# A change to a kernel

A Trainium2 kernel in raw Bass. Each change is traced through the code before it is run; then its result is given, and at the end why.

## The inputs

From the reference program:

~~~python
kernel_name = 'mk_xattn_seq_d2_seqx_r4_06a0a1'
~~~

The reference program's inputs, by name, type and shape:

~~~text
x: float32 [8, 100, 512]
ctx_2048: float32 [8, 361, 512]
mask_BxS2_bf1: bool [8, 361]
L0_xattn_ln1_scale: float32 [512]
L0_xattn_ln1_offset: float32 [512]
L0_xattn_wq1: float32 [512, 2048]
L0_xattn_bq1: float32 [2048]
L0_xattn_wk1: float32 [512, 2048]
L0_xattn_bk1: float32 [2048]
L0_xattn_wv1: float32 [512, 2048]
L0_xattn_bv1: float32 [2048]
L0_xattn_wo1: float32 [2048, 512]
L0_xattn_bo1: float32 [512]
L0_xattn_bias_k1: float32 [1, 1, 16, 128]
L0_xattn_bias_v1: float32 [1, 1, 16, 128]
L0_xattn_ln2_scale: float32 [512]
L0_xattn_ln2_offset: float32 [512]
L0_xattn_wq2: float32 [512, 2048]
L0_xattn_bq2: float32 [2048]
L0_xattn_wk2: float32 [512, 2048]
L0_xattn_bk2: float32 [2048]
L0_xattn_wv2: float32 [512, 2048]
L0_xattn_bv2: float32 [2048]
L0_xattn_wo2: float32 [2048, 512]
L0_xattn_bo2: float32 [512]
L0_xattn_bias_k2: float32 [1, 1, 16, 128]
L0_xattn_bias_v2: float32 [1, 1, 16, 128]
L0_xattn_ln_mlp_scale: float32 [512]
L0_xattn_ln_mlp_offset: float32 [512]
L0_xattn_w_fc1: float32 [512, 2048]
L0_xattn_b_fc1: float32 [2048]
L0_xattn_w_fc2: float32 [2048, 512]
L0_xattn_b_fc2: float32 [512]
L1_xattn_ln1_w: float32 [512]
L1_xattn_ln1_b: float32 [512]
L1_xattn_q_w: float32 [512, 512]
L1_xattn_q_b: float32 [512]
L1_xattn_k_w: float32 [512, 512]
L1_xattn_k_b: float32 [512]
L1_xattn_v_w: float32 [512, 512]
L1_xattn_v_b: float32 [512]
L1_xattn_cproj_w: float32 [512, 512]
L1_xattn_cproj_b: float32 [512]
L1_xattn_ln2_w: float32 [512]
L1_xattn_ln2_b: float32 [512]
L1_xattn_fc_w: float32 [512, 2048]
L1_xattn_fc_b: float32 [2048]
L1_xattn_proj_w: float32 [2048, 512]
L1_xattn_proj_b: float32 [512]
~~~

## The kernel

This version passes the check below. Parts that the changes do not touch are left out, as marked.

~~~python
import itertools
from contextlib import ExitStack
import concourse.bass as bass
from concourse import mybir
ALU = mybir.AluOpType
ACT = mybir.ActivationFunctionType
F32 = mybir.dt.float32
F32R = mybir.dt.float32r
U8 = mybir.dt.uint8
P = 128
BATCH, LQ, LK, D = 8, 100, 361, 512
NB = BATCH // 2
ROWS = NB * LQ
# ... lines 14 to 29 left out
NG = 12
# ... lines 31 to 34 left out
PB = 3
# ... lines 36 to 52 left out
def column_table():
    at, n = {}, 0
    for name, rows in COLUMNS:
        at[name] = n
        n += rows
    return at
def stage_of(G):
    return (G // 3) % 2, (G // 3) // 2
def heads(G):
    return GROUP_HEADS[G % 3] if 0 <= G < NG else 0
# ... lines 63 to 73 left out
TILES = [(G, b, j) for G in range(NG) for b in range(NB) for j in range(tiles_of(G))]
TILE = {tile: n for n, tile in enumerate(TILES)}
UNITS = [(G, b, c, k) for G in range(NG) for b in range(NB) for c in range(DC) for k in range(passes(G))]
UNIT = {unit: n for n, unit in enumerate(UNITS)}
NT, NU = len(TILES), len(UNITS)
NH = sum(heads(G) for G in range(NG))
def last_tile(G, b=NB - 1):
    return TILE[G, b, tiles_of(G) - 1] + 1
def last_unit(G, b=NB - 1, c=DC - 1):
    return UNIT[G, b, c, passes(G) - 1] + 1
def projections(G):
    now, before = heads(G), heads(G - 1)
    items = []
    extra = 0
    for h in range(now):
        items.append(("q", G, h))
        if h >= 2:
            items.append(("e", G, extra))
            extra += 1
    if before:
        items.append(("v", G - 1, 0))
    while extra < now:
        items.append(("e", G, extra))
        extra += 1
    for s in range(max(now, before)):
        if s + 1 < before:
            items.append(("v", G - 1, s + 1))
        if s < now:
            items.append(("k", G, s))
        if s < before:
            items.append(("o", G - 1, s))
    return items
PROJ = [projections(G) for G in range(NG + 1)]
PROJ_OUT = []
for items_ in PROJ:
    for kind_, G_, h_ in items_:
        if kind_ in "qv":
            PROJ_OUT.append((kind_, G_, h_, 0))
        elif kind_ == "k":
            PROJ_OUT += [(kind_, G_, h_, c_) for c_ in range(DC)]
PROJ_AT = {key: n for n, key in enumerate(PROJ_OUT)}
PROJ_HIGH = list(itertools.accumulate(key[0] != "v" for key in PROJ_OUT))
HEAD_AT = {("v", G, h): sum(heads(g) for g in range(G)) + h for G in range(NG) for h in range(heads(G))}
def proj_after(G):
    return sum(len([1 for key in PROJ_OUT if key[:2] in (("q", g), ("k", g), ("v", g - 1))]) for g in range(G + 1))
def sum_step(G, b, c, k):
    n = tiles_of(G)
    return n * (b + 1) + LAG + (c if n == 4 else [0, 0, 1, 1, 2, 2, 3, 4][2 * c + k])
def group_steps(G):
    return sum_step(G, NB - 1, DC - 1, passes(G) - 1) + 1
def sums_at(G, i):
    return [(b, c, k) for b in range(NB) for c in range(DC) for k in range(passes(G)) if sum_step(G, b, c, k) == i]
def natural_step(G, b, c):
    return sum_step(G, b - 1, c, passes(G) - 1) + 2
def naturals_at(G, i):
# ... lines 129 to 139 left out
def job_list():
    jobs = [(-1, n, item) for n, item in enumerate(item for items in PROJ for item in items if item[0] != "e")]
    def add(due, *key):
        jobs.append((due, len(jobs), key))
# ... lines 144 to 165 left out
FIRST_JOB = [sum(len([1 for item in items if item[0] != "e"]) for items in PROJ[:G]) for G in range(NG + 2)]
# ... lines 167 to 170 left out
    return key[0] in "ko" or key[0] == "b" and key[1] % NF > 0 or key[0] == "a" and key[1] % NF > 2
# ... lines 172 to 177 left out
def build(nc, T, out):
# ... lines 179 to 186 left out
    p_dram = nc.dram_tensor("p_rows", [NB * NG, BROWS], F32, kind="Internal").ap()
    e_dram = nc.dram_tensor("e_rows", [NG, 2, NB * BROWS], F32, kind="Internal").ap()
    q_dram = nc.dram_tensor("q_parts", [BATCH, P, 2, 4, LQ], F32, kind="Internal").ap()
    with ExitStack() as ctx:
        place = {"next": 16512}
        def sb(name, shape, dt, at=None, skip=0):
            size = 4 if dt != U8 else 1
            for s in shape[1:]:
                size *= s
            if at is None:
                where = place["next"]
                place["next"] += (size + 31) // 32 * 32
            else:
                where = at + skip
            place[name] = where
            assert where + size <= 229344, (name, where + size)
# ... lines 203 to 218 left out
        p0_col = sb("p0_col", [P, 20], F32)
# ... lines 220 to 225 left out
        nmax, denom, rden, eps = stat[:, 0:4], stat[:, 4:8], stat[:, 8:12], stat[:, 12:13]
# ... lines 227 to 232 left out
        HT = [hT0, hT1]
        ln_q = [sb("ln_q0", [P, DC, ROWS], F32, place["hT"]), sb("ln_q1", [P, DC, ROWS], F32, place["pT"], 19200)]
        ln_c = [sb("ln_c0", [P, DC, ROWS], F32, place["hT"], 4 * DC * ROWS),
                sb("ln_c1", [P, DC, ROWS], F32, place["pT"], 19200 + 4 * DC * ROWS)]
        part = [sb("part0", [P, MB, 2, ROWS], F32R, place["pT"]),
                sb("part1", [P, MB, 2, ROWS], F32R, place["QU"], 25600)]
        gtmp = [sb("gtmp0", [P, MB, ROWS], F32, place["pT"], 8 * MB * ROWS),
                sb("gtmp1", [P, MB, ROWS], F32, place["QU"])]
        w1 = sb("w1", [P, 4, 2, D], F32R, place["ctxN"] - 4096)
        w1_raw = sb("w1_raw", [P, 4, 2, D], F32, place["ctxN"] - 4096)
        mask_u8 = sb("mask_u8", [P, 2, 364], U8, place["p0_all"], 3200)
        q3 = sb("q3", [3 * HD1, 2, HG, 4 * LQ], F32R, place["QU"])
        k3 = sb("k3", [3 * HD1, 2, HG, LT], F32R, place["QU"], 12800)
        v1 = sb("v1", [P, 2, 2, TC * D], F32R, place["QU"], 25600)
        kw = sb("kw", [P, 4, 2, D], F32R, place["QU"], 50176)
        kw_raw = sb("kw_raw", [P, 4, 2, D], F32, place["QU"], 50176)
        kT = sb("kT", [P, 2, 2, LT], F32R, place["QU"], 66560)
        pT1 = sb("pT1", [P, 2, 2, TC * ROWS], F32R, place["pT"])
        prob1 = sb("prob1", [P, PB, PW], F32, place["prob"])
        mask_off = sb("mask_off", [P, 2, LT], F32, place["e_rows"])
# ... lines 253 to 259 stand in the diff
        ACC = [2, 3, 4, 7]
        UP_BANK = [[0, 1, 6], [0, 1, 5]]
        K1_BANK, X1_BANK, A1_BANK = 0, 1, 6
        T1_BANK = [4, 7]
        class S:
            pass
        def sem(name):
            return ctx.enter_context(nc.semaphore(name))
        S.cols_in = sem("cols_in")
        S.ident_cleared = sem("ident_cleared")
        S.ident_ready = sem("ident_ready")
        S.mean_ready = sem("mean_ready")
        S.prob_cleared = sem("prob_cleared")
        S.strip_cleared = sem("strip_cleared")
        S.extra_a = sem("extra_a")
        S.extra_ready = sem("extra_ready")
        S.eps_ready = sem("eps_ready")
        S.w_hi = sem("w_hi")
        S.wb_hi = sem("wb_hi")
        S.w_ready = sem("w_ready")
        S.proj_mm = sem("proj_mm")
        S.proj_hi = sem("proj_hi")
        S.proj_done = sem("proj_done")
        S.e_mm = sem("e_mm")
        S.e_copied = sem("e_copied")
        S.e_out = sem("e_out")
        S.e_in = sem("e_in")
        S.e_ready = sem("e_ready")
        S.e_put = sem("e_put")
        S.oc_mm = sem("oc_mm")
        S.s_mm = sem("s_mm")
        S.t_mm = sem("t_mm")
        S.u_mm = sem("u_mm")
        S.o_mm = sem("o_mm")
        S.nm_ready = sem("nm_ready")
        S.exp_ready = sem("exp_ready")
        S.rden_ready = sem("rden_ready")
        S.p_ready = sem("p_ready")
        S.pt_hi = sem("pt_hi")
        S.pt_lo = sem("pt_lo")
        S.p0_copied = sem("p0_copied")
        S.u_hi = sem("u_hi")
        S.u_lo = sem("u_lo")
        S.v_hi = sem("v_hi")
        S.v_lo = sem("v_lo")
        S.x_add = sem("x_add")
        S.ln_sum = sem("ln_sum")
        S.ln_mean = sem("ln_mean")
        S.ln_cent = sem("ln_cent")
        S.ln_sq = sem("ln_sq")
        S.ln_ss = sem("ln_ss")
        S.ln_var = sem("ln_var")
        S.ln_std = sem("ln_std")
        S.ln_rstd = sem("ln_rstd")
        S.ln_cs = sem("ln_cs")
        S.ln_y = sem("ln_y")
        S.ln_hi = sem("ln_hi")
        S.ln_lo = sem("ln_lo")
        S.up_mm = sem("up_mm")
        S.dn_mm = sem("dn_mm")
        S.m_mm = sem("m_mm")
        S.m_gelu = sem("m_gelu")
        S.m_hi = sem("m_hi")
        S.m_lo = sem("m_lo")
        S.m_add = sem("m_add")
        S.q1_mm = sem("q1_mm")
        S.q1_hi = sem("q1_hi")
        S.q1_lo = sem("q1_lo")
        S.mask_a = sem("mask_a")
        S.mask_ready = sem("mask_ready")
        S.k1_mm = sem("k1_mm")
        S.k1_hi = sem("k1_hi")
        S.k1_lo = sem("k1_lo")
        S.v1_mm = sem("v1_mm")
        S.v1_hi = sem("v1_hi")
        S.v1_lo = sem("v1_lo")
        S.s1_mm = sem("s1_mm")
        S.nm1_ready = sem("nm1_ready")
        S.exp1_ready = sem("exp1_ready")
        S.rden1_ready = sem("rden1_ready")
        S.p1_ready = sem("p1_ready")
        S.p1_act = sem("p1_act")
        S.t1_mm = sem("t1_mm")
        S.pt1_hi = sem("pt1_hi")
        S.pt1_lo = sem("pt1_lo")
        S.a_mm = sem("a_mm")
        S.y_hi = sem("y_hi")
        S.y_lo = sem("y_lo")
        S.at_in = sem("at_in")
        S.k1_out = [sem(f"k1_out{k}") for k in range(2)]
        S.k3_in = [sem(f"k3_in{k}") for k in range(2)]
        S.k1w_in = sem("k1w_in")
        S.k1w_hi = sem("k1w_hi")
        S.k1w_lo = sem("k1w_lo")
        S.v1w_in = sem("v1w_in")
        S.v1w_hi = sem("v1w_hi")
        S.v1w_lo = sem("v1w_lo")
        S.c_mm = sem("c_mm")
        S.c_add = sem("c_add")
        S.cT_hi = sem("cT_hi")
        S.cT_lo = sem("cT_lo")
        S.cN_hi = sem("cN_hi")
        S.cN_lo = sem("cN_lo")
        S.cN_last = sem("cN_last")
        S.x0_in = [sem(f"x0_in{k}") for k in range(2)]
        S.table_a = sem("table_a")
        S.x_in = [sem(f"x_in{k}") for k in range(2)]
        S.w_in = [sem(f"w_in{k}") for k in range(STAGE)]
        S.ctxT_in = [sem(f"ctxT_in{k}") for k in range(2)]
        S.ctx_saved = [sem(f"ctx_saved{k}") for k in range(2)]
        S.ctxN_in = [sem(f"ctxN_in{k}") for k in range(DC)]
        S.p0_out = [sem(f"p0_out{b}") for b in range(NB)]
        S.p0_in = [sem(f"p0_in{b}") for b in range(NB)]
        S.mask_in = [sem(f"mask_in{k}") for k in range(2)]
        S.qs_out = [sem(f"qs_out{k}") for k in range(2)]
        S.qm_in = [sem(f"qm_in{k}") for k in range(2)]
        S.out_saved = [sem(f"out_saved{k}") for k in range(2)]
# ... lines 377 to 386 left out
        def released(key):
            kind = key[0]
            if kind in "qv":
                return S.proj_mm, PROJ_AT[kind, key[1], key[2], 0] + 1
            if kind == "k":
                return S.proj_mm, PROJ_AT[kind, key[1], key[2], DC - 1] + 1
# ... lines 393 to 401 left out
        def source_of(key):
            kind = key[0]
            if kind in "qkvo":
                return T["w" + kind][stage_of(key[1])[1], first_head(key[1]) + key[2]]
            if kind in "ab":
                return T["f" + kind][key[1] // NF, key[1] % FF]
            return T[kind][key[-1]]
        def hT_c(hT, p_, c):
            return hT[:, p_, c * ROWS:(c + 1) * ROWS]
        def x_c(half, c):
            return xT[:, half, c * ROWS:(c + 1) * ROWS]
        def by_batch(t):
            return t.rearrange("p (b n) -> p b n", b=NB)
        def qu_head(p_, c, h):
            return by_batch(QU[:, p_, c])[:, :, h * LQ:(h + 1) * LQ]
        def q_head(p_, h):
            return by_batch(qT[:, p_])[:, :, h * LQ:(h + 1) * LQ]
        def tile_columns(G, b, j):
            return b * BROWS + j * tile_rows(G), b * BROWS + (j + 1) * tile_rows(G)
        def extra_strip(G, h):
            layer, n = stage_of(G)[1], 2 * MAXH
# ... lines 423 to 429 stand in the diff
            return bank[T_BANK[n % 2]][:, 0:TC * tile_rows(TILES[n][0])].rearrange("p (t n) -> p t n", t=TC)
        def sum_bank(G, b, c, k):
            first, last = pass_columns(G, k)
            return bank[U_BANK[UNIT[G, b, c, k] % 2]][:, 0:last - first]
        def sum_part(G, b, c, k, p_):
            first, last = pass_columns(G, k)
            return QU[:, p_, c, b * BROWS + first:b * BROWS + last]
        def v_slot(G, h):
            return HEAD_AT["v", G, h] % 2
        def p_rows(t, h):
            return t.rearrange("p (t n) -> p t n", t=TC)[:, :, h * LQ:(h + 1) * LQ]
        def turned(bank_):
            return bank_[:, 0:TC * LQ].rearrange("p (t n) -> p t n", t=TC)
        def head_col(name, G, h):
            layer = stage_of(G)[1]
            k = col[f"L0_xattn_{name}{layer + 1}"] + first_head(G) + h
            return cols[:, k:k + 1]
        def col_c(name, c):
            return cols[:, col[name] + c:col[name] + c + 1]
        def ctxT_c(i, c, t0=0, t1=LT):
            return [ctxT[:, i % 2, p_, c * LT + t0:c * LT + t1] for p_ in range(2)]
# ... lines 451 to 488 left out
        def ln_bank(li):
            if 1 <= li <= 4:
                return bank[N_BANK][:, 0:ROWS]
            return bank[{7: X1_BANK, 8: X1_BANK, 9: CPROJ_BANK[1]}.get(li, M_BANK)][:, 0:ROWS]
        def q1_bank(Q):
            return bank[[6, 5, 1, 6][Q] if Q < 4 else X1_BANK][:, 0:ROWS]
        def up_bank(f):
            return bank[UP_BANK[f // NF][f % NF % MB]][:, 0:ROWS]
# ... lines 497 to 500 left out
        def v1_bank(b, t):
            return bank[[5, 6, 1][t] if b == 0 else 5]
# ... lines 503 to 509 left out
        def _(sp):
# ... lines 511 to 517 left out
            def save_ctxT(i):
                sp.wait_ge(S.cT_lo, 2 * SAVED.index(i) + 2)
                for p_ in range(2):
                    sp.dma_start(c_dram[batch_of(i), :, p_], f32(ctxT[:, i % 2, p_, :])).then_inc(S.ctx_saved[i % 2], 16)
            def load_ctxT(i):
                if i >= 2:
                    before = i - 2
                    if before < NB * NG:
                        sp.wait_ge(S.s_mm, last_tile(before // NB, before % NB))
                        if before in SAVED:
                            sp.wait_ge(S.ctx_saved[before % 2], 32 * (SAVED.index(before) // 2 + 1))
                    else:
                        sp.wait_ge(S.k1_mm, 4 * (before - NB * NG) + 4)
                        sp.wait_ge(S.v1_mm, TC * (before - NB * NG) + TC)
                if loaded_raw(i):
                    sp.dma_start(ctxT_raw[:, i % 2, 1, :], T["ctx"][batch_of(i), :, NAT:NAT + TRA])\
                        .then_inc(S.ctxT_in[i % 2], 16)
                    return
                batch = batch_of(i) if i < NB * NG else i - NB * NG
                sp.wait_ge(S.ctx_saved[batch % 2], 32 * (batch // 2 + 1))
                for p_ in range(2):
                    sp.dma_start(f32(ctxT[:, i % 2, p_, :]), c_dram[batch, :, p_]).then_inc(S.ctxT_in[i % 2], 16)
            def load_ctxN(G, b, c):
                if b:
                    sp.wait_ge(S.u_mm, last_unit(G, b - 1, c))
                elif G:
# ... lines 544 to 546 left out
            def save_p0(G, b):
                size, n = tile_rows(G), tiles_of(G)
                sp.wait_ge(S.p0_copied, last_tile(G, b))
                sp.dma_start(p_dram[NB * G + b, 0:size * n].rearrange("(j r) -> r j", r=size),
                             p0_col[0:size, b * n:(b + 1) * n], allow_slow_non_contiguous=True).then_inc(S.p0_out[b], 16)
            def spread_p0(G, b):
                sp.wait_ge(S.p0_out[b], 16 * (G + 1))
                if G >= 1:
                    sp.wait_ge(S.proj_done, PROJ_AT["v", G - 1, heads(G - 1) - 1, 0] + 1)
                width = heads(G) * LQ
                sp.dma_start(p0_all[:, b, 0:width], p_dram[NB * G + b:NB * G + b + 1, 0:width]
                             .broadcast_to([P, width])).then_inc(S.p0_in[b], 16)
            def save_e(G):
                n = heads(G)
                sp.wait_ge(S.e_copied, G + 1)
# ... lines 562 to 565 left out
            def load_e(G):
                size = tile_rows(G)
# ... lines 568 to 570 left out
                for k in range(2):
                    sp.dma_start(e_part[0:size, k, 0:NB * tiles_of(G)],
                                 e_dram[G, k, 0:heads(G) * ROWS].rearrange("(t r) -> r t", r=size),
# ... lines 574 to 614 left out
            def load_values_weight():
                sp.wait_ge(S.proj_done, len(PROJ_OUT))
# ... lines 617 to 623 left out
                    sp.dma_start(kw_raw[:, j, 1, :], T["1k"][j]).then_inc(S.k1w_in, 16)
            def load_mask(b):
                if b < 2:
                    sp.wait_ge(S.proj_done, len(PROJ_OUT))
                else:
                    sp.wait_ge(S.mask_ready, b - 1)
                sp.dma_start(mask_u8[0:LQ, b % 2, 0:LK], T["mask"][b:b + 1, :].broadcast_to([LQ, LK]))\
                    .then_inc(S.mask_in[b % 2], 16)
            def save_out(half, c):
                sp.wait_ge(S.m_add, DC * (2 + half) + c + 1)
                sp.dma_start(out[half, :, c * ROWS:(c + 1) * ROWS], x_c(half, c)).then_inc(S.out_saved[half], 16)
            for k in range(2):
                a = slice(2 * k * ROWS, (2 * k + 2) * ROWS)
                sp.dma_start(xT[:, 0, a], T["x"][0, :, a]).then_inc(S.x0_in[k], 16)
            load_jobs(1)
            sp.dma_start(cols[:], T["cols"]).then_inc(S.cols_in, 16)
            load_jobs(STAGE)
            load_ctxT(0)
            load_jobs(STAGE + 2)
            load_ctxT(1)
            load_jobs(STAGE + MS)
            for c in range(DC):
                load_ctxN(0, 0, c)
# ... lines 647 to 652 stand in the diff
                        load_e(G)
                    if G == 0 and j == 5:
                        sp.dma_start(xT[:, 1], T["x"][1]).then_inc(S.x_in[1], 16)
                if G == NG:
                    break
                n = tiles_of(G)
                for i in range(group_steps(G)):
                    if G in RAW_GROUPS and i in (0, 1):
                        save_ctxT(NB * G + i)
# ... lines 662 to 677 stand in the diff
                load_jobs(jobs_due(T_MLP[0] + F - 1) + STAGE)
                if F in (4, 5):
                    load_mask(F - 4)
                if F == 5:
                    load_values_weight()
                if F == 7:
                    load_keys_weight()
            save_q(0)
            save_k(1)
            load_k(0)
            save_q(1)
            load_jobs(jobs_due(T_MLP[0] + NF) + STAGE)
            save_q(2)
            save_q(3)
            load_q(0)
            load_q(1)
            for s in range(NS + BEHIND):
                if s - 1 - S_Q1 in range(4):
                    save_q(4 + s - 1 - S_Q1)
                if s + 1 < NS:
                    load_k(s + 1)
# ... lines 699 to 709 left out
                if s % 4 == 1 and s // 4 + 2 < BATCH:
                    load_ctxT(NB * NG + s // 4 + 2)
# ... lines 712 to 721 left out
        def _(pool):
# ... lines 723 to 726 left out
            def place_free(key):
# ... lines 728 to 730 left out
                elif kind == "1c" and key[1] == 1:
                    pool.wait_ge(S.v1_mm, BATCH * TC)
                elif M_AT[key] >= MS:
                    pool.wait_ge(*released(IN_M[M_AT[key] - MS]))
            def split(j):
# ... lines 736 to 741 left out
                else:
                    place_free(key)
                    nc.gpsimd.tensor_scalar(hi, src, 1.0, 1.0, ALU.mult, ALU.mult).then_inc(S.w_hi, 1)
                    pool.wait_ge(S.w_hi, POOL_HIGH[j])
                nc.gpsimd.tensor_tensor(lo, src, f32(hi), ALU.subtract).then_inc(S.w_ready, 1)
            def convert_mask(b):
                if b < 2:
                    pool.wait_ge(S.proj_done, len(PROJ_OUT))
# ... lines 750 to 753 left out
                nc.gpsimd.tensor_scalar(mask, mask_u8[0:LQ, b % 2, 0:LK], 1.0, 1.0, ALU.mult, ALU.mult)\
                    .then_inc(S.mask_a, 1)
                pool.wait_ge(S.mask_a, b + 1)
                nc.gpsimd.tensor_scalar(mask, mask, -1.0, FMAX, ALU.add, ALU.mult).then_inc(S.mask_ready, 1)
# ... lines 758 to 776 left out
            def norm_scale(li):
                k = norm_buffer(li)
                pool.wait_ge(S.ln_rstd, 2 * li + 2)
                for c in range(DC):
                    y = ln_c[k][:, c, :]
                    pool.wait_ge(S.ln_cs, DC * BY_POOL.index(li) + c + 1)
                    nc.gpsimd.tensor_tensor(y, y, lnb[:, 1, :], ALU.mult).then_inc(S.ln_y, 1)
# ... lines 784 to 789 left out
            for G in range(NG + 1):
                for j in range(FIRST_JOB[G], FIRST_JOB[G + 1]):
                    split(j + MS)
                if G == NG:
# ... lines 794 to 796 left out
                for i in range(group_steps(G)):
# ... lines 798 to 813 left out
            for j in range(FIRST_JOB[NG + 1] + MS, len(JOBS)):
# ... lines 815 to 819 left out
        def _(pe):
            def split_mms(dst, parts_l, parts_r, first, last):
                order = [(0, 0), (0, 1), (1, 0)]
                for k, (a, b) in enumerate(order):
                    mm = pe.matmul(dst, parts_l[a], parts_r[b], start=first and k == 0,
# ... lines 825 to 828 left out
            def norm_ready(li):
                pe.wait_ge(S.ln_hi, DC * li + DC)
                pe.wait_ge(S.ln_lo, DC * li + DC)
            def first_mean():
                for c in range(DC):
                    pe.wait_ge(S.x0_in[c // 2], 16)
                    mm = pe.matmul(bank[M_BANK][:, 0:ROWS], mean_w[:], x_c(0, c), start=c == 0, stop=c == DC - 1)
                mm.then_inc(S.ln_mean, 1)
            def first_var():
                for c in range(DC):
                    pe.wait_ge(S.ln_sq, c + 1)
                    mm = pe.matmul(bank[T_BANK[0]][:, 0:ROWS], mean_w[:], ln_q[0][:, c, :], start=c == 0, stop=c == DC - 1)
                mm.then_inc(S.ln_var, 1)
            def norm_mean(li):
                pe.wait_ge(S.ln_sum, 3 * li)
                pe.matmul(ln_bank(li), mean_w[:], lnb[:, 0, :], start=True, stop=True)\
                    .then_inc(S.ln_mean, 1)
            def norm_var(li):
                pe.wait_ge(S.ln_ss, 3 * li)
                pe.wait_ge(S.ln_cent, DC * li + DC)
                pe.matmul(ln_bank(li), mean_w[:], lnb[:, 1, :], start=True, stop=True)\
# ... lines 850 to 857 stand in the diff
                if h == 0 and G:
                    pe.wait_ge(S.nm_ready, last_tile(G - 1))
                    if G % 3 == 0:
                        norm_ready(G // 3)
                        pe.wait_ge(S.ln_std, G // 3 + 1)
                proj_bank_free(("q", G, h, 0))
                for c in range(DC):
                    if G == 0 and h == 0:
                        pe.wait_ge(S.ln_hi, c + 1)
                        pe.wait_ge(S.ln_lo, c + 1)
                    mm = split_mms(proj_bank(("q", G, h, 0)), w_cols(key, c), [hT_c(hT0, 0, c), hT_c(hT0, 1, c)],
                                   c == 0, c == DC - 1)
                mm.then_inc(S.proj_mm, 1)
            def fold(G, h):
                key = ("k", G, h)
                tile_ready(key)
                pe.wait_ge(S.proj_done, PROJ_AT["q", G, h, 0] + 1)
                for c in range(DC):
                    proj_bank_free(("k", G, h, c))
                    split_mms(proj_bank(("k", G, h, c)), w_cols(key, c), [q_head(p_, h) for p_ in range(2)],
                              True, True).then_inc(S.proj_mm, 1)
# ... lines 879 to 884 stand in the diff
                                   start=h == 0 and p_ == 0, stop=h == heads(G) - 1 and p_ == 1)
                if h == heads(G) - 1:
                    mm.then_inc(S.e_mm, 1)
            def logits(n):
                G, b, j = TILES[n]
                i = NB * G + b
                if j == 0:
                    if loaded_raw(i):
                        pe.wait_ge(S.cT_lo, 2 * SAVED.index(i) + 2)
                    else:
                        pe.wait_ge(*context_in(i))
                if b == 0:
# ... lines 897 to 903 stand in the diff
                                   ctxT_c(i, c), c == 0, c == DC - 1)
                mm.then_inc(S.s_mm, 1)
            def turn(n):
                G, b, j = TILES[n]
                size = tile_rows(G)
                pe.wait_ge(S.p_ready, n + 1)
                if n >= 2:
                    pe.wait_ge(S.pt_lo, n - 1)
                if G and b == 0 and j < 2:
                    pe.wait_ge(S.x_add, DC * (G - 1) + 1 + j)
                for t in range(TC):
                    mm = pe.transpose(bank[T_BANK[n % 2]][:, t * size:(t + 1) * size],
                                      prob[0:size, n % PB, t * P:(t + 1) * P], ident[0:size, 0:size])
                mm.then_inc(S.t_mm, 1)
            def value_sums(G, b, c, k):
                un = UNIT[G, b, c, k]
                first, last = pass_columns(G, k)
                if c == 0 and k == 0:
                    pe.wait_ge(S.pt_lo, last_tile(G, b))
                if k == 0:
                    if b < NB - 1:
# ... lines 925 to 930 left out
                    pe.wait_ge(S.x_add, DC * G)
                for t in range(TC):
                    K = TK[t]
                    mm = split_mms(sum_bank(G, b, c, k), [ctxN[0:K, c, p_, t * P:(t + 1) * P] for p_ in range(2)],
                                   [pT[0:K, b % 2, p_, t * BROWS + first:t * BROWS + last] for p_ in range(2)],
                                   t == 0, t == TC - 1)
                mm.then_inc(S.u_mm, 1)
            def values(G, h):
                key = ("v", G, h)
                tile_ready(key)
                if h == 0:
                    pe.wait_ge(S.u_lo, last_unit(G))
                proj_bank_free(("v", G, h, 0))
                for c in range(DC):
                    mm = split_mms(proj_bank(("v", G, h, 0)), w_cols(key, c), [qu_head(p_, c, h) for p_ in range(2)],
                                   c == 0, c == DC - 1)
                mm.then_inc(S.proj_mm, 1)
            def project(G, h):
                key = ("o", G, h)
                tile_ready(key)
                last = h == heads(G) - 1
# ... lines 952 to 957 stand in the diff
                    if last and c < DC - 1:
                        mm.then_inc(S.oc_mm, 1)
                mm.then_inc(S.o_mm, 1)
            def up(f):
                key = ("a", f)
                tile_ready(key)
                if f < 2:
                    pe.wait_ge(S.proj_done, len(PROJ_OUT))
                elif f == NF:
                    pe.wait_ge(S.k1_lo, NS)
                elif f == NF + 1:
                    pe.wait_ge(S.ln_std, 9)
                elif f == 2:
                    pe.wait_ge(S.x_add, DC * NG - 1)
                elif f == NF + 2:
                    pe.wait_ge(S.v1_lo, BATCH * TC)
                else:
                    pe.wait_ge(S.m_gelu, f - MB + 1)
                li = {0: 4, FF: 5, 2 * FF: 8, 3 * FF: 9}
                if f in li:
                    norm_ready(li[f])
# ... lines 979 to 983 left out
            def down(f):
# ... lines 985 to 988 left out
                if f == 0:
                    pe.wait_ge(S.proj_done, len(PROJ_OUT))
                    pe.wait_ge(S.x_add, DC * NG)
                elif f == NF:
                    pe.wait_ge(S.nm1_ready, NU1)
                    pe.wait_ge(S.pt1_lo, NU1)
                elif f % FF == 0:
                    pe.wait_ge(S.m_add, DC * (f // FF))
                for c in range(DC):
                    mm = split_mms(bank[ACC[c]][:, 0:ROWS], w_cols(key, c), gelu_parts(f),
# ... lines 999 to 1015 left out
            def values1(b, t, chunks):
                i = NB * NG + b
                if chunks[0] == 0:
# ... lines 1019 to 1022 left out
                    elif b == 0:
# ... lines 1024 to 1032 left out
            def keys1(s, chunks):
                b, j = divmod(s, 4)
                i = NB * NG + b
# ... lines 1036 to 1045 left out
                for c in chunks:
                    w = [kw[:, j, p_, c * P:(c + 1) * P] for p_ in range(2)]
                    mm = split_mms(bank[K1_BANK][:, 0:LT], w, ctxT_c(i, c), c == 0, c == DC - 1)
                if c == DC - 1:
                    mm.then_inc(S.k1_mm, 1)
            def logits1(u):
# ... lines 1052 to 1061 left out
                pe.matmul(bank[2 + u % 2][0:LQ, 0:LT], q3[:, b % 2, i, j * LQ:(j + 1) * LQ], k3[:, s % 2, i, :],
                          start=True, stop=True).then_inc(S.s1_mm, 1)
            def turn1(u):
# ... lines 1065 to 1070 left out
                for t in range(TC):
                    mm = pe.transpose(bank[T1_BANK[u % 2]][:, t * LQ:(t + 1) * LQ], prob1[0:LQ, u % PB, t * P:(t + 1) * P],
                                      ident[0:LQ, 0:LQ])
                mm.then_inc(S.t1_mm, 1)
            def value_sums1(s, t):
# ... lines 1076 to 1084 left out
                mm = split_mms(bank[A1_BANK][:, 0:ROWS],
# ... lines 1086 to 1090 left out
            def project1(half, c):
# ... lines 1092 to 1101 left out
                for j in range(4):
                    mm = split_mms(bank[CPROJ_BANK[half]][:, 0:ROWS], w_cols(("1c", half, j), c),
# ... lines 1104 to 1109 left out
            for G in range(NG + 1):
                for kind, g, h in PROJ[G]:
                    if G == NG and (kind, h) == ("o", MAXH - 1):
# ... lines 1113 to 1115 left out
                    elif kind == "k":
                        fold(g, h)
                    elif kind == "e":
                        extra_logits(g, h)
                    elif kind == "v":
# ... lines 1121 to 1123 left out
                if G == NG:
# ... lines 1125 to 1127 left out
                for i in range(group_steps(G)):
                    if i < n:
                        logits(TILE[G, 0, 0] + i)
                    if LAG <= i < n + LAG:
                        turn(TILE[G, 0, 0] + i - LAG)
# ... lines 1133 to 1138 left out
            def mlp_steps(m):
                for F in range(NF):
                    if F + 2 < NF:
                        up(NF * m + F + 2)
                    elif m == 0 and F == NF - 2:
                        keys1(0, range(DC))
                    elif m == 0:
# ... lines 1146 to 1192 left out
        def _(act):
# ... lines 1194 to 1206 left out
            def norm_std(li):
                act.wait_ge(S.ln_var, li + 1)
                nc.scalar.activation(lnb[:, 0, :], ln_bank(li) if li else bank[T_BANK[0]][:, 0:ROWS], ACT.Sqrt, bias=eps)\
# ... lines 1210 to 1215 left out
            def query_high(G, h):
                act.wait_ge(S.proj_mm, PROJ_AT["q", G, h, 0] + 1)
                high(q_head(0, h), by_batch(proj_bank(("q", G, h, 0))), head_col("bq", G, h)).then_inc(S.proj_hi, 1)
            def fold_high(G, h, c):
                act.wait_ge(S.proj_mm, PROJ_AT["k", G, h, c] + 1)
# ... lines 1221 to 1225 left out
            def extra_copy(G):
# ... lines 1227 to 1229 left out
                high(e_rows[0:2 * MAXH, :], bank[E_BANK][0:2 * MAXH, 0:ROWS]).then_inc(S.e_copied, 1)
            def exponent(n):
                act.wait_ge(S.nm_ready, n + 1)
                size = tile_rows(TILES[n][0])
                x, k = prob[0:size, n % PB, 0:LT], n % PB
                nc.scalar.activation(x, x, ACT.Exp, scale=-1.0, bias=nmax[0:size, k:k + 1],
                                     accum_out=denom[0:size, k:k + 1]).then_inc(S.exp_ready, 1)
# ... lines 1237 to 1239 left out
            def value_high(G, h):
                act.wait_ge(S.proj_done, PROJ_AT["v", G, h, 0] + 1)
# ... lines 1242 to 1245 left out
            def gelu_high(f):
# ... lines 1247 to 1250 left out
                elif f == NF:
# ... lines 1252 to 1279 left out
            def key1_high(s):
# ... lines 1281 to 1283 left out
                high(kT[:, s % 2, 0, :], bank[K1_BANK][:, 0:LT], col_c("L1_xattn_k_b", s % 4)).then_inc(S.k1_hi, 1)
            def turned1_high(u):
                s, i = divmod(u, HG)
                act.wait_ge(S.t1_mm, u + 1)
                high(p_rows(pT1[:, s % 2, 0, :], i), turned(bank[T1_BANK[u % 2]])).then_inc(S.pt1_hi, 1)
# ... lines 1289 to 1293 left out
            def normalise1(u):
                act.wait_ge(S.rden1_ready, u + 1)
                x, k = prob1[0:LQ, u % PB, 0:LK], u % PB
                nc.scalar.activation(x, x, ACT.Identity, scale=rden[0:LQ, k:k + 1]).then_inc(S.p1_act, 1)
            def value_sum1_high(s):
# ... lines 1299 to 1303 left out
                high(heads_out[:, 0, :], bank[A1_BANK][:, 0:ROWS], col_c("L1_xattn_v_b", s % 4)).then_inc(S.y_hi, 1)
# ... lines 1305 to 1328 left out
            for G in range(NG + 1):
                j = FIRST_JOB[G]
                for kind, g, h in PROJ[G]:
                    if G == NG and (kind, h) == ("o", MAXH - 1):
# ... lines 1333 to 1335 left out
                    elif kind == "k":
                        for c in range(DC):
                            fold_high(g, h, c)
                    elif kind == "v":
# ... lines 1340 to 1346 left out
                    k = j - FIRST_JOB[G]
                    if G < NG and k in (5, 6, 7, 8):
# ... lines 1349 to 1352 left out
                if G == NG:
# ... lines 1354 to 1356 left out
                for i in range(group_steps(G)):
                    if LAG <= i < n + LAG:
                        turned_high(TILE[G, 0, 0] + i - LAG)
                    if i < n:
                        exponent(TILE[G, 0, 0] + i)
# ... lines 1362 to 1375 left out
            def mlp_steps(m):
                for F in range(NF):
# ... lines 1378 to 1381 left out
                    elif m == 0 and F == NF - 2:
                        tile_high(("b", NF * m + F + 1))
                        key1_high(0)
                    elif m == 0:
# ... lines 1386 to 1450 left out
        def _(dve):
# ... lines 1452 to 1493 left out
            def norm_scale(li, chunks=range(DC)):
                k = norm_buffer(li)
                dve.wait_ge(S.ln_rstd, 2 * li + 2)
                for c in chunks:
                    y = ln_c[k][:, c, :]
                    nc.vector.scalar_tensor_tensor(out=y, in0=y, scalar=col_c(norm_cols(li)[0], c),
                                                   in1=lnb[:, 1, :], op0=ALU.mult, op1=ALU.mult).then_inc(S.ln_y, 1)
            def norm_low(li, chunks=range(DC)):
                k = norm_buffer(li)
                for c in chunks:
                    dve.wait_ge(S.ln_hi, DC * li + c + 1)
                    low(hT_c(HT[k], 1, c), ln_c[k][:, c, :], col_c(norm_cols(li)[1], c), hT_c(HT[k], 0, c))\
                        .then_inc(S.ln_lo, 1)
            def query_low(G, h):
                key = ("q", G, h, 0)
                dve.wait_ge(S.proj_hi, PROJ_HIGH[PROJ_AT[key]])
                low(q_head(1, h), by_batch(proj_bank(key)), head_col("bq", G, h), q_head(0, h)).then_inc(S.proj_done, 1)
            def fold_low(G, h, c):
                key = ("k", G, h, c)
                dve.wait_ge(S.proj_hi, PROJ_HIGH[PROJ_AT[key]])
                rest(qu_head(1, c, h), by_batch(proj_bank(key)), qu_head(0, c, h)).then_inc(S.proj_done, 1)
            def extra_add(G):
                n, size = NB * tiles_of(G), tile_rows(G)
                dve.wait_ge(S.e_in, 32 * (G + 1))
                nc.vector.tensor_tensor(e_col[0:size, 0:n], e_part[0:size, 0, 0:n], e_part[0:size, 1, 0:n], ALU.add)\
                    .then_inc(S.e_ready, 1)
            def put_extra(n):
# ... lines 1521 to 1527 stand in the diff
                nc.vector.tensor_copy(bank[2 + n % 2][0:size, 1:2], e_col[0:size, at:at + 1]).then_inc(S.e_put, 1)
            def maximum(n):
                k, size = n % PB, tile_rows(TILES[n][0])
                dve.wait_ge(S.s_mm, n + 1)
                dve.wait_ge(S.e_put, n + 1)
                if n >= PB:
                    dve.wait_ge(S.t_mm, n - PB + 1)
                nc.vector.tensor_scalar(prob[0:size, k, 0:LT], bank[2 + n % 2][0:size, 1:LT + 1], -SCALE0, None,
                                        ALU.mult, ALU.min, accum_out=nmax[0:size, k:k + 1]).then_inc(S.nm_ready, 1)
            def normalise(n):
                G, b, j = TILES[n]
                k, size = n % PB, tile_rows(G)
                dve.wait_ge(S.exp_ready, n + 1)
                nc.vector.reciprocal(rden[0:size, k:k + 1], denom[0:size, k:k + 1]).then_inc(S.rden_ready, 1)
# ... lines 1542 to 1554 stand in the diff
                rest(turned_to(G, b, j, 1), turned_from(n), turned_to(G, b, j, 0)).then_inc(S.pt_lo, 1)
            def value_sum_low(G, b, c, k):
                dve.wait_ge(S.u_hi, UNIT[G, b, c, k] + 1)
                rest(sum_part(G, b, c, k, 1), sum_bank(G, b, c, k), sum_part(G, b, c, k, 0)).then_inc(S.u_lo, 1)
            def value_add(G, h):
                layer, at = stage_of(G)[1], HEAD_AT["v", G, h]
                dve.wait_ge(S.proj_mm, PROJ_AT["v", G, h, 0] + 1)
                if h == 0:
                    for b in range(NB):
                        dve.wait_ge(S.p0_in[b], 16 * (G + 1))
                if at >= 2:
                    dve.wait_ge(S.v_lo, at - 1)
                k = first_head(G) + h
                nc.vector.scalar_tensor_tensor(
                    out=by_batch(tmp[:, v_slot(G, h), :]), in0=p0_all[:, :, h * LQ:(h + 1) * LQ],
                    scalar=extra_v[:, layer, k:k + 1], in1=by_batch(proj_bank(("v", G, h, 0))),
                    op0=ALU.mult, op1=ALU.add).then_inc(S.proj_done, 1)
            def value_low(G, h):
                k = v_slot(G, h)
                dve.wait_ge(S.v_hi, HEAD_AT["v", G, h] + 1)
                low(v_parts[:, k, 1, :], tmp[:, k, :], head_col("bv", G, h), v_parts[:, k, 0, :]).then_inc(S.v_lo, 1)
            def projected(G, c):
# ... lines 1577 to 1581 left out
                add_to_x(half, c, bank[O_BANK[c]][:, 0:ROWS], f"L0_xattn_bo{layer + 1}" if G % 3 == 0 else None)\
# ... lines 1583 to 1587 left out
            def mlp_add(f):
                m, half = divmod(f // FF, 2)
                for c in range(DC):
# ... lines 1591 to 1594 left out
                    add_to_x(half, c, bank[ACC[c]][:, 0:ROWS], mlp[m][1]).then_inc(S.m_add, 1)
# ... lines 1596 to 1604 left out
            def key1_low(s):
                dve.wait_ge(S.k1_hi, s + 1)
                low(kT[:, s % 2, 1, :], bank[K1_BANK][:, 0:LT], col_c("L1_xattn_k_b", s % 4), kT[:, s % 2, 0, :])\
                    .then_inc(S.k1_lo, 1)
            def maximum1(u):
# ... lines 1610 to 1615 left out
                nc.vector.tensor_tensor_reduce(out=prob1[0:LQ, k, 0:LK], in0=bank[2 + u % 2][0:LQ, 0:LK],
# ... lines 1617 to 1619 left out
            def inverse1(u):
                k = u % PB
                dve.wait_ge(S.exp1_ready, u + 1)
                nc.vector.reciprocal(rden[0:LQ, k:k + 1], denom[0:LQ, k:k + 1]).then_inc(S.rden1_ready, 1)
            def normalise1(u):
# ... lines 1625 to 1627 left out
                nc.vector.tensor_scalar(x, x, rden[0:LQ, k:k + 1], None, ALU.mult).then_inc(S.p1_ready, 1)
            def turned1_low(u):
                s, i = divmod(u, HG)
                dve.wait_ge(S.pt1_hi, u + 1)
                rest(p_rows(pT1[:, s % 2, 1, :], i), turned(bank[T1_BANK[u % 2]]), p_rows(pT1[:, s % 2, 0, :], i))\
                    .then_inc(S.pt1_lo, 1)
            def value_sum1_low(s):
                dve.wait_ge(S.y_hi, s + 1)
                low(heads_out[:, 1, :], bank[A1_BANK][:, 0:ROWS], col_c("L1_xattn_v_b", s % 4), heads_out[:, 0, :])\
# ... lines 1637 to 1643 left out
            def projected1(half, c):
                dve.wait_ge(S.c_mm, DC * half + c + 1)
                add_to_x(half, c, bank[CPROJ_BANK[half]][:, 0:ROWS], "L1_xattn_cproj_b").then_inc(S.c_add, 1)
            def context_low(i):
                for k in range(2):
                    a = slice(k * HALF_T, (k + 1) * HALF_T)
                    dve.wait_ge(S.cT_hi, 2 * SAVED.index(i) + k + 1)
# ... lines 1651 to 1671 left out
                dve.wait_ge(S.extra_a, 2 + 2 * layer)
                nc.vector.tensor_tensor(lower, raw, f32(high), ALU.subtract).then_inc(S.extra_ready, 1)
                nc.vector.tensor_tensor(extra_v[:, layer, :], cols[:, bias_v:bias_v + HEADS],
                                        cols[:, bv:bv + HEADS], ALU.subtract).then_inc(S.extra_ready, 1)
            norm_rstd(0)
            dve.wait_ge(S.extra_ready, 4)
            dve.wait_ge(S.prob_cleared, 1)
            norm_scale(0)
            norm_low(0)
            for G in range(NG + 1):
                k = 0
                late = None
                for kind, g, h in PROJ[G]:
                    if G == NG and (kind, h) == ("o", MAXH - 1):
                        gelu_low(0)
                    if kind == "q":
                        query_low(g, h)
                    elif kind == "k":
                        for c in range(DC):
                            fold_low(g, h, c)
                    elif kind == "v":
# ... lines 1693 to 1700 stand in the diff
                        context_low(NB * G + k - 3)
                    k += kind != "e"
                if G == NG:
# ... lines 1704 to 1715 stand in the diff
                        turned_low(first + i - LAG)
                    if i < n:
                        normalise(first + i)
                    if G in RAW_GROUPS and i in (7, 11):
                        context_low(NB * G + i // 4 + 1)
                    for b, c, k in sums_at(G, i):
                        value_sum_low(G, b, c, k)
                    for b, c in naturals_at(G, i):
                        if b == NB - 1:
                            natural_low(G, b, c)
                    if G in LN_GROUP and i in (7, 8):
                        norm_centre(LN_GROUP[G], (2 * (i - 7), 2 * (i - 7) + 1))
                    if G in LN_GROUP and i in (14, 15):
                        norm_rstd(LN_GROUP[G], (i - 14,))
                    if G in LN_GROUP and i in (19, 20):
                        norm_low(LN_GROUP[G], (2 * (i - 19), 2 * (i - 19) + 1))
            def mlp_steps(m):
                for F in range(NF):
                    if F + 2 < NF:
                        gelu_low(NF * m + F + 2)
                    elif m == 0 and F == NF - 2:
                        key1_low(0)
                    elif m == 0:
# ... lines 1739 to 1816 left out
def kernel(**inputs):
# ... lines 1818 to 1826 left out
    a = {k: _np.asarray(v) for k, v in inputs.items()}
# ... lines 1828 to 1849 left out
    for name, value in host.items():
# ... lines 1851 to 1859 left out
~~~

## The check

Each version is built for the chip and then run in the instruction-level simulator with its race detector on. The run must end, and the outputs must be finite and agree with the reference within bounds. A version can fail by a data race, a semaphore race, a deadlock, NaN or inf, wrong values, a read of memory that it has not written, or a refusal by the build. The simulator fills memory that was never written with NaN and refuses most reads of bytes that still belong to an earlier tile. The race detector takes semaphore waits and drains, with what follows from them, as order. Queue order serves between TensorE's matmuls and transposes, except in the row-tile case below; on another engine it does not order a compute instruction's write after an earlier compute instruction's read, whatever the distance. It also counts as data races, when nothing orders them, two engines on one PSUM bank and 32-partition quadrant, reads included; two matmuls from different row tiles of one tiling mode into one bank and quadrant; and two Pool instructions in which different Q7 cores both read or both write the same 16 partitions, the cores being counted from each operand's start partition. A wait on an engine's compute instruction covers its earlier compute instructions. Most reads of SBUF or PSUM bytes last written under another tensor's name are refused, padding included.

## Change 1, to the kernel above

~~~diff
--- before.py
+++ after.py
@@ -253,7 +253,7 @@
         qs = [sb("qs0", [P, 2, ROWS], F32R, place["lnb"]), sb("qs1", [P, 2, ROWS], F32R, place["QU"], 72352)]
         attnT, heads_out = [hT1, hT0], qs[1]
         bank = [ctx.enter_context(nc.psum_tensor(f"bank{i}", [P, 512], F32)) for i in range(8)]
-        M_BANK, N_BANK, E_BANK = 5, 0, 3
+        M_BANK, N_BANK, E_BANK = 5, 0, 4
         T_BANK = [4, 5]
         U_BANK = [6, 7]
         O_BANK = [4, 5, 6, 7]
@@ -423,7 +423,7 @@
             at = n * (layer * HEADS + first_head(G) + h) + MAXH - 1 - h
             return strip[:, at:at + n]
         def proj_bank(key):
-            return bank[PROJ_AT[key] % 3][:, 0:ROWS]
+            return bank[PROJ_AT[key] % 4][:, 0:ROWS]
         def turned_to(G, b, j, p_):
             return pT[:, b % 2, p_].rearrange("p (t n) -> p t n", t=TC)[:, :, j * tile_rows(G):(j + 1) * tile_rows(G)]
         def turned_from(n):
@@ -647,6 +647,8 @@
             for G in range(NG + 1):
                 for j in range(FIRST_JOB[G], FIRST_JOB[G + 1]):
                     load_jobs(j + 1 + MS + STAGE)
+                    if G and j - FIRST_JOB[G] == 2:
+                        spread_p0(G - 1, NB - 1)
                     if G < NG and j - FIRST_JOB[G] == heads(G) + 1:
                         save_e(G)
                     if G < NG and j - FIRST_JOB[G] == heads(G) + 3:
@@ -662,16 +664,18 @@
                     if G in RAW_GROUPS and i in (2 * n, 3 * n):
                         save_ctxT(NB * G + i // n)
                     if i < NB * n and i % n == n - 1:
-                        load_ctxT(NB * G + i // n + 2)
-                    if i < NB * n and i % n == n - 1:
+                        if i // n < NB - 1:
+                            load_ctxT(NB * G + i // n + 2)
                         save_p0(G, i // n)
-                    if i >= 2 and i - 2 < NB * n and (i - 2) % n == n - 1:
-                        spread_p0(G, (i - 2) // n)
+                        if i // n > 0:
+                            spread_p0(G, i // n - 1)
                     for b, c, k in sums_at(G, i):
                         if k == passes(G) - 1 and b < NB - 1:
                             load_ctxN(G, b + 1, c)
                         elif k == passes(G) - 1 and G < NG - 1:
                             load_ctxN(G + 1, 0, c)
+                    if i == group_steps(G) - 4:
+                        load_ctxT(NB * G + NB + 1)
             for F in range(NF):
                 if F == NF - 1:
                     save_k(0)
@@ -850,8 +854,8 @@
                     .then_inc(S.ln_var, 1)
             def proj_bank_free(key):
                 n = PROJ_AT[key]
-                if n >= 3:
-                    pe.wait_ge(S.proj_done, n - 2)
+                if n >= 4:
+                    pe.wait_ge(S.proj_done, n - 3)
             def queries(G, h):
                 key = ("q", G, h)
                 tile_ready(key)
@@ -879,6 +883,8 @@
             def extra_logits(G, h):
                 pe.wait_ge(S.extra_ready, 4)
                 pe.wait_ge(S.proj_done, PROJ_AT["q", G, h, 0] + 1)
+                if h == 0 and G:
+                    pe.wait_ge(S.pt_lo, last_tile(G - 1))
                 for p_ in range(2):
                     mm = pe.matmul(bank[E_BANK][0:2 * MAXH, 0:ROWS].rearrange("p (b n) -> p b n", b=NB),
                                    extra_strip(G, h), q_head(p_, h),
@@ -897,7 +903,8 @@
                     pe.wait_ge(S.proj_done, PROJ_AT["k", G, j + 1, DC - 1] + 1)
                     if j == 0:
                         pe.wait_ge(S.proj_done, proj_after(G))
-                pe.wait_ge(S.e_put, n + 1)
+                if n >= 2:
+                    pe.wait_ge(S.e_put, n + 1)
                 first, last = tile_columns(G, b, j)
                 for c in range(DC):
                     mm = split_mms(bank[2 + n % 2][0:tile_rows(G), 2:LT + 2], [QU[:, p_, c, first:last] for p_ in range(2)],
@@ -952,6 +959,8 @@
                 pe.wait_ge(S.v_lo, HEAD_AT["v", G, h] + 1)
                 if h == 0:
                     pe.wait_ge(S.pt_lo, last_tile(G))
+                    if G < NG - 1:
+                        pe.wait_ge(S.e_copied, G + 2)
                 for c in range(DC):
                     mm = split_mms(bank[O_BANK[c]][:, 0:ROWS], w_cols(key, c), two(v_parts[:, v_slot(G, h)]),
                                    h == 0, last)
@@ -1521,7 +1530,9 @@
                 G = TILES[n][0]
                 size, at = tile_rows(G), n - TILE[G, 0, 0]
                 dve.wait_ge(S.e_ready, G + 1)
-                if at < 2:
+                if n < 2:
+                    dve.wait_ge(S.s_mm, n + 1)
+                elif at < 2:
                     dve.wait_ge(S.proj_mm, proj_after(G))
                 else:
                     dve.wait_ge(S.nm_ready, n - 1)
@@ -1542,13 +1553,12 @@
                 dve.wait_ge(S.rden_ready, n + 1)
                 x = prob[0:size, k, 0:LT]
                 at = n - TILE[G, 0, 0]
+                nc.vector.tensor_scalar(x, x, rden[0:size, k:k + 1], None, ALU.mult).then_inc(S.p_ready, 1)
                 if b == 0 and j == 0 and G:
                     for k_ in range(NB):
                         dve.wait_ge(S.p0_out[k_], 16 * G)
-                nc.vector.tensor_scalar(p0_col[0:size, at:at + 1], x[:, 0:1], rden[0:size, k:k + 1], None, ALU.mult)\
-                    .then_inc(S.p0_copied, 1)
-                dve.wait_ge(S.p0_copied, n + 1)
-                nc.vector.tensor_scalar(x, x, rden[0:size, k:k + 1], None, ALU.mult).then_inc(S.p_ready, 1)
+                dve.wait_ge(S.p_ready, n + 1)
+                nc.vector.tensor_copy(p0_col[0:size, at:at + 1], x[:, 0:1]).then_inc(S.p0_copied, 1)
             def turned_low(n):
                 G, b, j = TILES[n]
                 dve.wait_ge(S.pt_hi, n + 1)
@@ -1693,8 +1703,17 @@
                         value_add(g, h)
                     if late is not None:
                         value_low(*late)
-                    late = (g, h) if kind == "v" else None
+                        late = None
+                    if kind == "v":
+                        if PROJ[G][PROJ[G].index((kind, g, h)) + 1][0] == "k":
+                            late = (g, h)
+                        else:
+                            value_low(g, h)
                     if (kind, h) == ("o", heads(G - 1) - 1):
+                        if G < NG:
+                            extra_add(G)
+                            put_extra(TILE[G, 0, 0])
+                            put_extra(TILE[G, 0, 0] + 1)
                         for c in range(DC):
                             projected(g, c)
                     if G in RAW_GROUPS and k in (3, 4) and kind != "e":
@@ -1704,12 +1723,14 @@
                     gelu_low(1)
                     break
                 first, n = TILE[G, 0, 0], NB * tiles_of(G)
-                extra_add(G)
-                put_extra(first)
-                put_extra(first + 1)
+                if G == 0:
+                    extra_add(G)
+                    put_extra(first)
                 for i in range(group_steps(G)):
                     if i < n:
                         maximum(first + i)
+                    if G == 0 and i == 0:
+                        put_extra(first + 1)
                     if i + 2 < n:
                         put_extra(first + i + 2)
                     if LAG <= i < n + LAG:
~~~

### Trace

1. Hunks in order.
 - `E_BANK` 3 → 4.
 - `proj_bank` goes over four banks (0 to 3) instead of three.
 - SP: `spread_p0(G - 1, NB - 1)` moves to job offset 2 of the next group. The other spreads shift, and the last `load_ctxT` moves to step `group_steps(G) - 4`.
 - PE: `proj_bank_free` waits for `n - 3`. `extra_logits` gains a `pt_lo` wait. `logits` drops its `e_put` wait for n < 2. `project` gains an `e_copied` wait.
 - DVE: `put_extra` for n < 2 waits on `s_mm`. `normalise` writes the probabilities first and then copies column 0. `value_low` is deferred only before a "k". `extra_add` and two `put_extra` calls move to the last "o" item, ahead of `projected`.

2. `E_BANK` 4 is also `T_BANK[0]` and `O_BANK[0]`. Does the extra-logit matmul overwrite a transposed tile still being read? `pe.wait_ge(S.pt_lo, last_tile(G - 1))` covers DVE's `rest`. That instruction follows `pt_hi`, so the ACT read is covered too. The `o` matmuls into bank 4 wait for `e_copied >= G + 2`, and `project` receives the previous group, so this is the copy of the current group. The new E_BANK sharing closes there.

3. Projection bank 3 is the odd logits bank. The first `q` of a group waits for `S.nm_ready, last_tile(G - 1)`, so the `maximum` reads of banks 2 and 3 are finished. Four outputs may be in flight: output n waits for `proj_done >= n - 3`, that is, for output n - 4 with the same bank. That count is right.

4. G == 0: `logits(0)` writes columns 2 onward of bank 2 with no `e_put` wait, and `put_extra(0)` waits for `s_mm >= 1` before it writes column 1. `put_extra(1)` comes after `maximum(0)` and waits for `s_mm >= 2`. `logits(1)` needs no `e_put`. `logits(2)` waits for `e_put >= 3`, from `put_extra(2)`, which waits for `nm_ready >= 1`. Engine against engine on banks 2 and 3 is ordered, and no cycle appears.

5. `normalise`: the scaling of x increments `p_ready`, and DVE waits for `p_ready >= n + 1` before `tensor_copy` reads x[:, 0:1]. That is a wait on the producer, as the Trainium skill's VectorE page demands for a same-engine read after write. The `p0_out` wait still stands before the `p0_col` write. PE's transposes only read `prob`. The next writer of that slot, `maximum(n + 3)`, is on DVE, and it follows later waits on DVE's own semaphores such as `p_ready` or `rden_ready`. `normalise(n + 1)` waits for `p_ready >= n + 2`, a later DVE instruction whose completion covers the earlier copy. Nothing is found here.

6. The moved `put_extra` calls: can a projection bank still hold data that ACT or DVE must read? For G >= 1 the wait is `dve.wait_ge(S.proj_mm, proj_after(G))`, which counts PE's matmuls only. In the old place, after the whole item loop, DVE had already run `fold_low` for every k, and each `fold_low` waits on `proj_hi`. The new place is the item `("o", heads(G - 1) - 1)`. Is that after the last k? In `projections`, each s appends v(s + 1), k(s), o(s), under `s < now` and `s < before`. With now <= before the last k precedes the last o. With now = before + 1, the list ends k(before - 1), o(before - 1), k(before): one k comes after.

7. Does a group with more heads than its predecessor exist? `GROUP_HEADS` is left out, but `sum_step` has separate tables for 4 tiles with one pass and other tile counts with two passes, and `MAXH` is kept beside `heads(G)`, so the head counts differ inside the cycle of three. `heads(G)` uses `G % 3` over NG = 12, so an unequal cycle must rise at some G in 1 to 3.

8. Run that group, with b = heads(G - 1) and final item k(b). Its four chunks take PROJ_AT m to m + 3, thus all four banks 0 to 3, banks 2 and 3 among them. PE: the last chunk needs `proj_done >= m`. All earlier outputs have been finished by DVE before o(b - 1), so PE issues all four and `proj_mm` reaches `proj_after(G)`. No deadlock arises at this point.
 DVE now passes the wait and runs `put_extra(first)` and `put_extra(first + 1)`: `tensor_copy(bank[2 + n % 2][0:size, 1:2], ...)` writes column 1 of banks 2 and 3. `fold_high` on ACT for k(b) reads those same banks after `proj_mm`, and nothing between the two engines orders it: DVE has not waited for the `proj_hi` of these chunks. DVE's own `fold_low(b, c)` runs later and reads a column already overwritten.
 So there is an ACT read against a DVE write on one bank and quadrant, in overlapping bytes. The PSUM page of the Trainium skill names this pairing as a collision. The values would be wrong as well, since the high part and remainder of column 1 come from different data.

9. `spread_p0` at offset 2: for G < NG, offset 2 is a q, as heads are three or more, or at lowest v0. For G = NG there are no q items, so the order is v0, v1, o0, and offset 2 is o0. SP calls `load_jobs(j + 1 + MS + STAGE)` first. Its body is left out. Judging by the prologue's `load_jobs(STAGE + MS)` and pool's `released(IN_M[M_AT[key] - MS])`, that load appears to need job j = o0 released. But o0 waits for `v_lo`, which follows `value_add`, which waits for `p0_in[NB - 1]` at 16 * NG, which is the very spread queued behind the load. This looks like a cycle at the tail of the stage, though it rests partly on unseen lines, and it comes much later in the run than step 8.

10. Other places, briefly. `value_low` at once after `value_add` waits for `v_hi`, which ACT gives after `proj_done`: no cycle. The delayed `load_ctxT(NB * G + NB + 1)` keeps its own waits.

11. Weighing: step 8 occurs at the first group that gains a head, at the latest G = 3, on every schedule, because no semaphore orders ACT's `fold_high` with the early `put_extra`. Step 9 could only appear at G = NG. The forecast is a data race in PSUM banks 2 and 3, with a hang as the second candidate.

Verdict before the run: it fails with a data race (chance of passing: 6 in 100).

### Result

The version failed with a data race.

~~~text
PsumBankConflict: PSUM bank conflict (core 0): DVE WRITE(bank2) and the earlier Activation READ(bank2) both use PSUM bank 2, partitions 0-31, and nothing orders them: the earlier instruction is Activation instruction #267 and engine DVE is only synchronized with Activation instructions through #266.
Prior Instruction I-20045 : ACT Activation wait:S[proj_mm]>=87 out=[dt.float32r@QU_49_set+500:[[19200, 128], [600, 4], [1, 100]]] in=[dt.float32@bank2_set:[[512, 128], [1, 400]], 0, 1, 0] func=ActivationFunctionType.Identity  update:S[proj_hi]++1
Current Instruction I-25144 : DVE TensorCopy wait:S[proj_mm]>=90 out=[dt.float32@bank2_set+1:[[512, 120], [1, 1]]] in=[dt.float32@e_col_63_set:[[20, 120], [1, 1]]]  update:S[e_put]++1
~~~

## Trying a fix

Steps 6 to 8: Activation #267, waiting `proj_mm` >= 87, reads bank2 into `QU` at offset 500, head 5 chunk 0. The DVE copy waits only `proj_mm` >= 90, runs before that `fold_low`, and is ordered through #266. Step 9's likely SP cycle is mended too, by putting the spread before the load.

~~~diff
--- before.py
+++ after.py
@@ -647,7 +647,7 @@
             for G in range(NG + 1):
                 for j in range(FIRST_JOB[G], FIRST_JOB[G + 1]):
-                    load_jobs(j + 1 + MS + STAGE)
                     if G and j - FIRST_JOB[G] == 2:
                         spread_p0(G - 1, NB - 1)
+                    load_jobs(j + 1 + MS + STAGE)
                     if G < NG and j - FIRST_JOB[G] == heads(G) + 1:
                         save_e(G)
@@ -1711,5 +1711,5 @@
                             value_low(g, h)
                     if (kind, h) == ("o", heads(G - 1) - 1):
-                        if G < NG:
+                        if G < NG and heads(G) <= heads(G - 1):
                             extra_add(G)
                             put_extra(TILE[G, 0, 0])
@@ -1724,7 +1724,9 @@
                     break
                 first, n = TILE[G, 0, 0], NB * tiles_of(G)
-                if G == 0:
+                if heads(G) > heads(G - 1):
                     extra_add(G)
                     put_extra(first)
+                    if G:
+                        put_extra(first + 1)
                 for i in range(group_steps(G)):
                     if i < n:
~~~

Groups that gain a head place column 1 after every `fold_low`, whose `proj_hi` waits cover the Activation reads; other groups keep the early place, where the last k is already behind. Each tile still gets one `put_extra`. At `G == NG` the spread no longer stands behind the load tied to o0, while v1's release needs only matmuls. The remaining risk is a fault in left-out lines that the early stop hid. Chance of passing: 83 in 100.

The patched version deadlocked.

~~~text
DeadlockException: Deadlock detected!
simulate(): machine quiescent with 6 timeline(s) still parked — deadlock:
  Core 0: SP waits for PL, PL waits for ACT, ACT waits for DVE, DVE waits for SP.
  Core 0: SP is stuck at I-1516 (DMACopy, kernel.py:516): w_ready (Sem111) is 248 and must be >= 249. PL I-3735 (TensorTensor, kernel.py:750) would add 1, but PL is stuck at it; 147 more instructions would add to it.
  Core 0: PL is stuck at I-3735 (TensorTensor, kernel.py:750): wb_hi (Sem110) is 123 and must be >= 124. ACT I-22579 (Activation, kernel.py:1204) would add 1, but comes 3 instructions after I-22575, where ACT is stuck; 124 more instructions would add to it.
[cut]
~~~

### A second try, on top of the first

The race is gone, so its cause held; the cycle of step 9 now shows, and the first patch moved the spread too little. Counting the items of `PROJ` without "e" gives 244 jobs before `G == NG`. SP wants `w_ready` 249, job 248, the o1 there; it is also the 124th k or o job, matching `wb_hi` 124. ACT reaches that high part 3 instructions after I-22575, likely the value high part of v0, which needs `proj_done` from `value_add`. DVE there needs `p0_in[NB - 1]`, whose spread SP holds back until offset 2, likely behind the load of offset 0 or 1. A repair must issue the spread before the first load of that group. Earlier groups begin with q items, which need no `p0_in`, so offset 2 stays there.

~~~diff
--- before.py
+++ after.py
@@ -647,5 +647,5 @@
             for G in range(NG + 1):
                 for j in range(FIRST_JOB[G], FIRST_JOB[G + 1]):
-                    if G and j - FIRST_JOB[G] == 2:
+                    if G and j - FIRST_JOB[G] == (2 if G < NG else 0):
                         spread_p0(G - 1, NB - 1)
                     load_jobs(j + 1 + MS + STAGE)
~~~

At `G == NG` the spread now precedes every load of that group. Its own waits, `p0_out` of a save already issued and the `proj_done` of the values of group `NG - 2`, need none of those loads, so DVE, ACT, Pool and SP can go on in turn. The counts of `p0_in` stay the same. What remains is the tail after this point, which no run of the changed version has reached, with its many left-out lines. Chance of passing: 86 in 100.

The patched version passed the check.

The pass confirms both patches together; no run tested the spread's new place alone, and the patched version was not run on a chip. It cures the faults, giving up the early `put_extra` calls in groups that gain a head. The tries' "likely" readings of `load_jobs` and the order on ACT rest on left-out lines. The first try's "v1's release needs only matmuls" missed the high part that ACT makes for the load.

## Why change 1 failed

The race rule, two engines unordered on one bank and quadrant, is in the message and the Trainium skill's PSUM page. Before the change the calls stood after the whole item loop, behind every `fold_low` and its `proj_hi` wait. A chip would be harmed: the page reports collisions with wrong data, and by program order `fold_low` reads column 1 of banks 2 and 3 after it was overwritten.

The second fault is a deadlock: a queue may not wait for something that depends on an instruction standing later in that same queue. SP waited for a converted weight while the spread that DVE needed stood behind that wait. The message is cut before DVE's own wait; that it is for `p0_in` follows from `value_add` and from the pass once the spread stood first. Before the change `spread_p0(G, (i - 2) // n)` ran within the group's own steps, so the last spread preceded each load of the `G == NG` item loop.

The trace in hindsight. The race forecast was right. Step 8 decided it, with the right engines, banks and missing `proj_hi` wait; its m is 86. Step 7 inferred unequal head counts, since `GROUP_HEADS` is left out; the message bears it out, the rise being at G = 2.

Step 9's cycle at the tail was real: the second run showed it once the race was gone. Its place, `G == NG`, fits. Its link does not fit that run: SP was not held by the release of o0 at offset 2 but by `w_ready`, behind a high part from ACT, and likely at offset 0 or 1. The first try followed step 9's link and moved the spread only ahead of the offset-2 load. The patched version issues it at offset 0 there. Step 10 on `v_hi` leans on left-out lines.

To carry over. When a PSUM write is moved earlier in an engine's program, check that its own or earlier waits cover every other engine's reads and writes of that bank and quadrant, not only the matmuls, and walk the item order for the group whose head count rises. When a DMA is moved later in a queue, check each wait now ahead of it, through every engine.
